# A change to a kernel

A Trainium2 kernel in raw Bass. Each change is traced through the code before it is run; then its result is given, and at the end why.

## The inputs

From the reference program:

~~~python
kernel_name = 'mk_xattn_ffn_d1_seqx_r4_1e1269'
~~~

The reference program's inputs, by name, type and shape:

~~~text
x: float32 [4, 512, 512]
ctx_512: float32 [4, 512, 128]
L0_xattn_W0: float32 [8, 128, 64]
L0_xattn_a_self0: float32 [8, 64]
L0_xattn_a_neigh0: float32 [8, 64]
L0_xattn_b0: float32 [8, 64]
L0_xattn_W1: float32 [8, 512, 64]
L0_xattn_a_self1: float32 [8, 64]
L0_xattn_a_neigh1: float32 [8, 64]
L0_xattn_b1: float32 [8, 64]
L0_ffn_gate_up_proj: float32 [4, 512, 1024]
L0_ffn_down_proj: float32 [4, 512, 512]
~~~

## The kernel

This version passes the check below. Parts that the changes do not touch are left out, as marked.

~~~python
from contextlib import ExitStack
import concourse.bass as bass
from concourse import mybir
F32 = mybir.dt.float32
F32R = mybir.dt.float32r
BF16 = mybir.dt.bfloat16
I32 = mybir.dt.int32
U32 = mybir.dt.uint32
ALU = mybir.AluOpType
ACT = mybir.ActivationFunctionType
AX = mybir.AxisListType
RMAX = bass.bass_isa.ReduceOp.max
RSUM = bass.bass_isa.ReduceOp.add
P = 128
RING = 9
HEXP = 4
Q = 32
YB = 3
WARM = 28
HI, LO = 0, 1
TERMS = ((HI, HI), (HI, LO), (LO, HI))
LN_EPS = 1e-5
MASK = 1e10
ROUNDINGS = 2.0 ** -20
UNDERFLOW = 110.0
GENERAL_SIGNALS = (
# ... lines 27 to 34 left out
class General:
    def __init__(self, nc, gen, sems, bank, dram, sizes):
        self.nc, self.t, self.s, self.bank, self.dram = nc, gen, sems, bank, dram
        self.B, self.N, self.D, self.F_IN, self.H, self.FO, self.E, self.KC, self.DI = sizes
        self.loads = (4, self.KC + 3)
    def layer_no(self, b, layer):
        return b * 2 + layer
    def head_no(self, b, layer, h):
        return b * (2 * self.H) + h + layer * self.H
    def unit(self, b, layer, h, e):
        return b * (2 * self.H * self.E) + h * self.E + (layer * self.H * self.E + e)
    def chunk_no(self, b, layer, c):
        return b * (1 + self.KC) + layer + c
    def sync(self, sp):
        t, s, d, B, E, KC, H = self.t, self.s, self.dram, self.B, self.E, self.KC, self.H
# ... lines 50 to 88 left out
        t, s, B, E, nc = self.t, self.s, self.B, self.E, self.nc
# ... lines 90 to 104 left out
        t, s, B, E, KC, H, nc, bank = self.t, self.s, self.B, self.E, self.KC, self.H, self.nc, self.bank
# ... lines 106 to 154 left out
    def vector(self, dve):
        t, s, B, E, KC, H, FO = self.t, self.s, self.B, self.E, self.KC, self.H, self.FO
        nc, bank, unit = self.nc, self.bank, self.unit
# ... lines 158 to 161 left out
            def adj(e):
                return (t["x"][:, e, :].rearrange("p (g r) -> p g r", r=E),
                        t["mask"][:, e, :, :].rearrange("p r g -> p g r"), s["adj"])
# ... lines 165 to 226 left out
        with dve.Fori(0, E) as g:
            def free():
                dve.wait_ge(s["turned"], 1 + g * KC + B * (1 + KC))
# ... lines 230 to 240 left out
            for b in range(B):
                dve.wait_ge(s["down"], 1 + g * B + (b + 1))
                nc.vector.tensor_tensor(t["x"][:, b, :], t["x"][:, b, :], bank[3][:, :], ALU.add)\
                    .then_inc(s["out"], 1)
    def tensor(self, pe):
        t, s, B, E, KC, H, FO, DI = self.t, self.s, self.B, self.E, self.KC, self.H, self.FO, self.DI
        nc, bank = self.nc, self.bank
# ... lines 248 to 319 left out
def build(nc, x, ctx, W0, a_self0, a_neigh0, b0, W1, a_self1, a_neigh1, b1, gate_up, down, out,
          ctx_t, W0_t, W1_t, b0_t, b1_t, gate_up_t, down_t):
    B, N, D = x.shape
    F_IN = ctx.shape[2]
    H, _, FO = W0.shape
    E = gate_up.shape[0]
    KC = D // P
    DI = down.shape[1]
# ... lines 328 to 330 left out
    out_rows = out.rearrange("b (g e) d -> b e g d", e=E)
    ctx_rows = ctx.rearrange("b (g t) f -> b g t f", t=E)
    y_table = [nc.dram_tensor(f"y_table{b}", [N, D], F32).ap() for b in range(B)]
    f_table = [nc.dram_tensor(f"f_table{b}", [N, 1], U32).ap() for b in range(B)]
    y_rows = [table.rearrange("(g t) d -> t g d", t=E) for table in y_table]
    f_rows = [table.rearrange("(g e) o -> g (e o)", e=E) for table in f_table]
    with ExitStack() as stack:
        def sem(name):
            return stack.enter_context(nc.semaphore(name))
        def sb_in(where):
            return lambda name, shape, dt=F32: where.enter_context(nc.sbuf_tensor(name, shape, dt))
        main = ExitStack()
        sb = sb_in(main)
        x_sb = sb("x_sb", [P, B, E, D])
        acts = sb("acts", [P, 2, KC, 2, D], F32R)
        wide = sb("wide", [P, KC, 2, D], F32R)
        ring = sb("ring", [P, RING, 2, 2 * D], F32R)
# ... lines 348 to 388 left out
        inner_parts = wide
# ... lines 390 to 395 left out
        BEFORE_WIDE = B * E * D + 4 * KC * D
        BEFORE_CTX = BEFORE_WIDE + 2 * KC * D + 4 * RING * D
# ... lines 398 to 445 left out
            "down": gsb("gen_down", [P, KC, D]),
            "xn": gsb("gen_xn", [P, B, D]),
            "silu": gsb("gen_silu", [P, D]),
            "inner": gsb("gen_inner", [P, KC, B * P]),
        }
        bank = [stack.enter_context(nc.psum_tensor(f"bank{i}", [P, 512], F32)) for i in range(8)]
        Z_BANK = (0, 1, 2, 3, 4, 5, 6, 1, 4, 7, 6, 0, 4, 6, 3, 7)
        Y_BANK = (7, 0, 2, 3, 5, 1, 2, 3, 7, 5, 0, 1, 2, 6, 5, 0)
        XN_BANK = (4, 3, 3, 3, 2, 5, 3, 4)
        GATE_BANK = (4, 7, 5, 6, 2, 5, 2, 3, 3, 2, 7, 4, 6, 3, 3, 7)
        UP_BANK = (1, 2, 0, 0, 6, 0, 6, 0, 0, 6, 2, 0, 5, 6, 0, 1)
        IN_BANK = (6, 1, 1, 3)
        DOWN_BANK = (4, 7, 1, 7, 4, 7, 5, 1, 7, 1, 4, 2, 5, 4, 6, 3)
        SURE_BANK = 0
        x_loaded = [sem(f"x_loaded{b}") for b in range(B)]
        ctx_loaded = [sem(f"ctx_loaded{b}") for b in range(B)]
        w_loaded = [sem(f"w_loaded{f}") for f in range(3)]
        w0_first = sem("w0_first")
        b0_loaded = sem("b0_loaded")
        b0_made = sem("b0_made")
        b1_loaded = sem("b1_loaded")
        ring_loaded = [sem(f"ring_loaded{s}") for s in range(RING)]
        y_stored = [sem(f"y_stored{t}") for t in range(E)]
        f_stored = [sem(f"f_stored{b}") for b in range(B)]
        ff_loaded = [[sem(f"ff_loaded{b}_{v}") for v in range(2)] for b in range(B)]
        gathered = [[sem(f"gathered{b}_{v}") for v in range(2)] for b in range(B)]
        again_loaded = sem("again_loaded")
        out_stored = sem("out_stored")
# ... lines 474 to 503 left out
        xn_made = sem("xn_made")
# ... lines 505 to 508 left out
        xnT_lo = sem("xnT_lo")
        gate_done = sem("gate_done")
        up_done = sem("up_done")
        silu_made = sem("silu_made")
        in_made = sem("in_made")
        in_hi = sem("in_hi")
        first_in_lo = sem("first_in_lo")
        in_lo = sem("in_lo")
        in_lo_dve = sem("in_lo_dve")
        in_read = sem("in_read")
        in_turned = sem("in_turned")
        down_done = sem("down_done")
        out_made = sem("out_made")
        small_made = sem("small_made")
        all_made = sem("all_made")
        bound_step = sem("bound_step")
        sure_made = sem("sure_made")
        sure_counted = sem("sure_counted")
        flag_made = sem("flag_made")
        W1_v = W1.rearrange("h (c p) o -> p c h o", p=P)
        GU_v = gate_up.rearrange("e (k p) d -> e p k d", p=P)
        DN_v = down.rearrange("e (i p) d -> e p i d", p=P)
        FIRST_KINDS = (("G", 0), ("G", 1), ("G", 2), ("G", 3), ("D", 0), ("D", 1))
        KINDS = (("G", 0), ("G", 1), ("D", 0), ("G", 2), ("G", 3), ("D", 1))
        PER_E = len(KINDS)
        def kind_of(r):
            return (KINDS if r >= PER_E else FIRST_KINDS)[r % PER_E]
        def gu_ring(e, c):
            return PER_E * e + (KINDS if e else FIRST_KINDS).index(("G", c))
        def dn_ring(e, j):
            return PER_E * e + (KINDS if e else FIRST_KINDS).index(("D", j))
        R_LO_DVE = (1, 5, 6, 7, 8, 9, 10, 11, 12, 13, 14, 15, 16, 17, 18, 19, 20, 21, 22, 23)
        H_LO_DVE = (0, 1, 2, 3, 9, 10, 12, 13, 14, 15)
        IN_LO_DVE = (4, 5, 6, 7, 8, 9, 10, 11)
        BELOW_DVE = (0, 2)
        def wait_r_lo(engine, r):
            if r in R_LO_DVE:
                engine.wait_ge(r_lo_dve, R_LO_DVE.index(r) + 1)
            else:
                engine.wait_ge(r_lo, r + 1 - sum(g < r for g in R_LO_DVE))
        def wait_h_lo(engine, n):
            if n in H_LO_DVE:
                engine.wait_ge(h_lo, H_LO_DVE.index(n) + 1)
            else:
                engine.wait_ge(h_lo_pool, n + 1 - sum(g < n for g in H_LO_DVE))
        def wait_in_lo(engine, n):
            if n in IN_LO_DVE:
                engine.wait_ge(in_lo_dve, IN_LO_DVE.index(n) + 1)
            else:
                engine.wait_ge(in_lo, n - KC + 1 - sum(g < n for g in IN_LO_DVE))
        gen_sems = {name: sem("gen_" + name) for name in GENERAL_SIGNALS}
        general = General(nc, gen, gen_sems, bank, dict(
            x=x_rows, ctx=ctx_rows, W0=W0, a_self0=a_self0, a_neigh0=a_neigh0, b0=b0, W1=W1_v, a_self1=a_self1,
            a_neigh1=a_neigh1, b1=b1, gate_up=GU_v, down=DN_v, out=out), (B, N, D, F_IN, H, FO, E, KC, DI))
        def unless_sure(engine, program):
            engine.wait_ge(flag_made, 1)
            n_sure = engine.value_load(flag[0:1, 0:1])
            with engine.If(n_sure < B * N):
                engine.wait_ge(out_stored, 16 * B * E)
                program(engine)
        def unless_sure_hinted(engine, program, mark):
            engine.wait_ge(flag_made, 1)
            n_sure = engine.value_load(flag[0:1, 0:1])
            name = f"general_{nc.next_id()}"
            engine.br_lt(n_sure, B * N, on_true=name + "_run", on_false=name + "_end").branch_hint(mark)
            with nc.body(name + "_run", valid_engines=[engine.engine]):
                engine.wait_ge(out_stored, 16 * B * E)
                program(engine)
                engine.br(name + "_end")
            nc.switch_bb(name + "_end")
        block = stack.enter_context(nc.Block(no_gpsimd_drain=True))
        @block.sync
        def _(sp):
            def load_ctx(b):
                sp.dma_start(ctxT[:, b, :], ctx_t[b]).then_inc(ctx_loaded[b], 16)
            def load_b1(_):
                sp.dma_start(b1_rows[:, :], b1_t).then_inc(b1_loaded, 16)
            def load_w(f):
                sp.dma_start(wide_raw[:, 2 * f - 2:2 * f, LO, :], W1_t[f - 1]).then_inc(w_loaded[f], 16)
            def load_x(b):
                sp.dma_start(x_sb[:, b, :, :], x_rows[b]).then_inc(x_loaded[b], 16)
            def load_r(r):
                if r >= RING:
                    e, (kind, c) = (r - RING) // PER_E, kind_of(r - RING)
                    if kind == "G":
                        sp.wait_ge(up_done, KC * e + (c + 1 if e else KC))
                    elif c == 0 and e:
                        sp.wait_ge(in_read, (KC - 1) * (e - 1) + 2)
                    else:
                        sp.wait_ge(down_done, B * (e + 1))
                elif r == 6:
                    sp.wait_ge(h_done, KC * 3)
# ... lines 601 to 603 left out
                src = gate_up_t[r // PER_E, c] if kind == "G" else down_t[r // PER_E, c]
                sp.dma_start(ring_raw[:, r % RING, LO, :], src).then_inc(ring_loaded[r % RING], 16)
            def store_y(n):
                sp.wait_ge(y_made, n + 1)
                sp.dma_start(y_rows[n // E][n % E], val[:, n % E, :]).then_inc(y_stored[n % E], 16)
            def store_f(b):
                sp.wait_ge(f_made, E * (b + 1))
                sp.dma_start(f_rows[b], f_row[:, b, :]).then_inc(f_stored[b], 16)
            def move_xn(e):
                if e == 2:
                    sp.wait_ge(y_done, E * B)
                else:
                    sp.wait_ge(up_done, 2 * KC)
                sp.wait_ge(xn_blocked, B * (e - 1))
                for i in range(P // Q):
                    for q in range(P // Q):
                        src = blocks[Q * i:Q * (i + 1), :, :, :].rearrange("r (k q) b t -> r k q (b t)", q=P // Q)
                        sp.dma_start(acts_raw[Q * q:Q * (q + 1), (e - 1) % 2, :, LO, i * P:(i + 1) * P],
                                     src[:, :, q, :]).then_inc(xn_moved[e - 2], 16)
            def store_out(e, b):
                sp.wait_ge(out_made, B * e + b + 1)
                sp.dma_start(out_rows[b, e], x_sb[:, b, e, :]).then_inc(out_stored, 16)
            def again_ctx():
                for t in range(E):
                    sp.wait_ge(y_stored[t], 16 * B)
                sp.dma_start(val[:, :, :].rearrange("p b (t f) -> p b t f", t=E),
                             ctx_rows.rearrange("b g t f -> g b t f")).then_inc(again_loaded, 16)
            def again_w():
                sp.wait_ge(small_made, 1)
                sp.wait_ge(y_made, B * E)
                sp.dma_start(val[:, 0:2, :], W1_t[0]).then_inc(again_loaded, 16)
                sp.dma_start(val[:, 2:4, :], W1_t[1]).then_inc(again_loaded, 16)
                sp.dma_start(yexp[:, 0, :], W0_t).then_inc(again_loaded, 16)
                for j, a in enumerate((a_self0, a_neigh0, a_self1, a_neigh1)):
                    sp.dma_start(a_abs[:, j, :], a).then_inc(again_loaded, 16)
            def again_x(b):
                if b == 0:
                    sp.wait_ge(small_made, 6)
                else:
                    sp.wait_ge(xstat_made, E * b)
                sp.dma_start(val[:, :, :], x_rows[b]).then_inc(again_loaded, 16)
# ... lines 645 to 710 left out
            again_x(2)
            again_x(3)
            store_out(1, 2)
            store_out(1, 3)
            store_out(2, 0)
            load_r(23)
            store_out(2, 1)
            store_out(2, 2)
            store_out(2, 3)
            store_out(3, 0)
            store_out(3, 1)
            store_out(3, 2)
            store_out(3, 3)
            unless_sure(sp, general.sync)
            sp.wait_ge(out_stored, 16 * B * E)
        @block.gpsimd
        def _(pool):
            nc.gpsimd.memset(ones[:, :], 1.0).then_inc(consts_made, 1)
            nc.gpsimd.memset(ident[:, :], 0.0).then_inc(consts_made, 1)
            nc.gpsimd.memset(minus_one[:, :], -1.0).then_inc(consts_made, 1)
            nc.gpsimd.memset(rowmax[:, :], 0.0).then_inc(consts_made, 1)
            nc.gpsimd.memset(minus_half[:, :], -0.5).then_inc(consts_made, 1)
            pool.wait_ge(consts_made, 5)
            nc.gpsimd.affine_select(out=ident[:, :], in_=ident[:, :], compare_op=ALU.not_equal, fill=1.0, base=0,
                                    pattern=[[-1, P]], channel_multiplier=1).then_inc(consts_made, 1)
            def l0_parts(n, loaded, raw, parts):
                pool.wait_ge(loaded, 16)
                nc.gpsimd.tensor_copy(parts[:, HI, :], raw).then_inc(l0_hi, 1)
                pool.wait_ge(l0_hi, n + 1)
                nc.gpsimd.tensor_tensor(parts[:, LO, :], raw, parts[:, HI, :].bitcast(F32), ALU.subtract)\
                    .then_inc(l0_lo, 1)
            def w0_parts():
                pool.wait_ge(w0_first, 16)
                l0_parts(0, w_loaded[0], W0_f[:, :], W0p)
            def ctx_parts(n, b):
                l0_parts(n, ctx_loaded[b], ctxT[:, b, :], ctxp[b])
            def r_low(r):
                pool.wait_ge(r_hi, r + 1)
                nc.gpsimd.tensor_tensor(ring[:, r % RING, LO, :], ring_raw[:, r % RING, LO, :],
                                        ring[:, r % RING, HI, :].bitcast(F32), ALU.subtract).then_inc(r_lo, 1)
            def h_low(b, c):
                n = KC * b + c
                pool.wait_ge(h_hi, n + 1)
                nc.gpsimd.tensor_tensor(hT[:, b % 2, c, LO, :], hexp[:, n % HEXP, :],
                                        hT[:, b % 2, c, HI, :].bitcast(F32), ALU.subtract).then_inc(h_lo_pool, 1)
            def follow(b, e):
                pool.wait_ge(f_stored[b], 16)
                if e >= 2:
                    pool.wait_ge(ff_loaded[b][e % 2], 16)
                nc.gpsimd.indirect_dma_start(
                    out=ff_row[:, b, e:e + 1], out_offset=None, in_=f_table[b][:, :],
                    in_offset=bass.IndirectOffsetOnAxis(ap=f_row[:, b, e:e + 1], axis=0))\
                    .then_inc(ff_loaded[b][e % 2], 16)
            def gather(b, e):
                for t in range(E):
                    pool.wait_ge(y_stored[t], 16 * (b + 1))
                pool.wait_ge(ff_loaded[b][e % 2], 16 * (e // 2 + 1))
                pool.wait_ge(row_found, E * b + e + 1)
                if e >= 2:
                    pool.wait_ge(x2stat_made, B * (e - 2) + b + 1)
                nc.gpsimd.indirect_dma_start(
                    out=x_sb[:, b, e, :], out_offset=None, in_=y_table[b][:, :],
                    in_offset=bass.IndirectOffsetOnAxis(ap=ff_row[:, b, e:e + 1], axis=0),
                    compute_op=ALU.add).then_inc(gathered[b][e % 2], 16)
            def x2_inverse(e, b):
                last = b + 1 if e == 0 else b + 2
                pool.wait_ge(x2mv_made, 2 * (B * e + last))
                nc.gpsimd.tensor_tensor(rstd[:, e, b:last], veps[:, e, b:last], minus_half[:, b:last], ALU.pow)\
                    .then_inc(rstd_made, 1)
            def inner_low(e, c):
                n = KC * e + c
                pool.wait_ge(in_hi, n + 1)
                nc.gpsimd.tensor_tensor(inner_parts[:, c, LO, :], sil[:, c, :],
                                        inner_parts[:, c, HI, :].bitcast(F32), ALU.subtract).then_inc(in_lo, 1)
            def x_inverse():
                pool.wait_ge(xmv_made, B * E + 1)
                nc.gpsimd.tensor_tensor(xrstd[:, :], xveps[:, :], minus_half[:, :], ALU.pow).then_inc(xmv_made, 1)
            def all_maxima():
                pool.wait_ge(small_made, 6)
                nc.gpsimd.partition_all_reduce(allmax[:, :], rowmax[:, :], P, RMAX).then_inc(all_made, 1)
                nc.gpsimd.partition_all_reduce(allsum[:, :], rowsum[:, :], P, RSUM).then_inc(all_made, 1)
# ... lines 792 to 808 left out
            follow(1, 1)
            pool.wait_ge(xn_made, 1)
            r_low(3)
            gather(1, 0)
# ... lines 813 to 855 left out
        def _(act):
            def w_high(f):
                act.wait_ge(w_loaded[f], 16)
                nc.scalar.mul(W1p[:, 2 * f - 2:2 * f, HI, :], wide_raw[:, 2 * f - 2:2 * f, LO, :], -1.0)\
                    .then_inc(w_hi, 1)
            def r_high(r):
                act.wait_ge(ring_loaded[r % RING], 16 * (r // RING + 1))
                nc.scalar.copy(ring[:, r % RING, HI, :], ring_raw[:, r % RING, LO, :]).then_inc(r_hi, 1)
            def h_exp_of(b, c):
                n = KC * b + c
                act.wait_ge(h_done, n + 1)
                if n >= HEXP:
                    wait_h_lo(act, n - HEXP)
                nc.scalar.activation(hexp[:, n % HEXP, :], bank[Z_BANK[n]][:, :], ACT.Exp, bias=b0_col[:, c:c + 1])\
                    .then_inc(h_exp, 1)
            def h_below(b, c):
                n = KC * b + c
                act.wait_ge(h_exp, n + 1)
                nc.scalar.activation(hexp[:, n % HEXP, :], hexp[:, n % HEXP, :], ACT.Relu, bias=ones[:, 0:1],
                                     scale=-1.0).then_inc(h_rest, 1)
            def h_high(b, c):
                n = KC * b + c
                act.wait_ge(h_made, n + 1)
                if b >= 2:
                    act.wait_ge(y_done, E * (b - 1))
                if n in BELOW_DVE:
                    nc.scalar.mul(hT[:, b % 2, c, HI, :], hexp[:, n % HEXP, :], -1.0).then_inc(h_hi, 1)
                else:
                    nc.scalar.copy(hT[:, b % 2, c, HI, :], hexp[:, n % HEXP, :]).then_inc(h_hi, 1)
            def seed(n):
                if n == 0:
                    act.wait_ge(warm_done, WARM)
                    act.wait_ge(b1_loaded, 16)
                nc.scalar.activation(bank[Y_BANK[n]][:, :], b1_rows[:, :], ACT.Identity, bias=ones[:, 0:1])\
                    .then_inc(y_seeded, 1)
            def y_exp_of(n):
                act.wait_ge(y_done, n + 1)
                if n >= YB:
                    act.wait_ge(y_made, n - YB + 1)
                nc.scalar.activation(yexp[:, n % YB, :], bank[Y_BANK[n]][:, :], ACT.Exp, bias=minus_one[:, 0:1])\
                    .then_inc(y_exp, 1)
            def turned_xn(e, b):
                n = B * e + b
                act.wait_ge(xn_turned, n + 1)
                turned = bank[XN_BANK[n]][:, :].rearrange("p (k g) -> p k g", k=KC)
                if e == 0:
                    if b >= 2:
                        act.wait_ge(up_done, b - 1)
                    nc.scalar.copy(first_xnT[:, b % 2, :, HI, :], turned).then_inc(xnT_hi, 1)
                else:
                    act.wait_ge(y_done, E * (B - 1))
                    nc.scalar.copy(xnT[:, (e - 1) % 2, :, HI, b * P:(b + 1) * P], turned).then_inc(xnT_hi, 1)
            def moved_xn(e, k):
                act.wait_ge(xn_moved[e - 2], 16 * 16)
                nc.scalar.copy(xnT[:, (e - 1) % 2, k, HI, :], acts_raw[:, (e - 1) % 2, k, LO, :]).then_inc(xnT_hi, 1)
            def first_silu(b):
                act.wait_ge(gate_done, b + 1)
                if b == 1:
                    act.wait_ge(h_done, KC * B)
                if b >= 2:
                    act.wait_ge(in_turned, b - 1)
                nc.scalar.activation(first_sil[:, 1 - b % 2, :], bank[GATE_BANK[b]][:, :], ACT.Silu)\
                    .then_inc(silu_made, 1)
            def first_inner_high(b):
                act.wait_ge(in_turned, b + 1)
                if b == 0:
                    act.wait_ge(h_done, KC * B)
                if b >= 2:
                    act.wait_ge(down_done, b - 1)
                nc.scalar.copy(first_parts[:, b % 2, :, HI, :],
                               bank[IN_BANK[b]][:, :].rearrange("p (c g) -> p c g", c=KC)).then_inc(in_hi, 1)
# ... lines 927 to 939 left out
            def inner_high(e, c):
                n = KC * e + c
                act.wait_ge(in_made, n + 1)
                if e == 1:
                    act.wait_ge(y_done, E * B)
                elif c < KC - 1:
                    act.wait_ge(in_read, (KC - 1) * (e - 2) + c + 1)
                else:
                    act.wait_ge(down_done, B * e)
                nc.scalar.copy(inner_parts[:, c, HI, :], sil[:, c, :]).then_inc(in_hi, 1)
            act.dma_start(W0_f[:, 0:P], W0_t[:, 0:P]).then_inc(w0_first, 16)
            act.dma_start(b0_col[:, :], b0_t).then_inc(b0_loaded, 16)
            act.dma_start(W0_f[:, P:D], W0_t[:, P:D]).then_inc(w_loaded[0], 16)
            act.wait_ge(consts_made, 3)
            nc.scalar.activation(colsum[:, :], ones[:, :], ACT.Exp)
            act.wait_ge(b0_loaded, 16)
            nc.scalar.mul(b0_neg[:, :], b0_col[:, :], -1.0).then_inc(b0_made, 1)
            h_exp_of(0, 0)
            w_high(1)
            h_exp_of(0, 1)
            h_exp_of(0, 2)
            h_high(0, 0)
            seed(0)
            h_below(0, 1)
            h_exp_of(0, 3)
            act.wait_ge(h_made, 1)
            seed(1)
            h_high(0, 1)
            h_below(0, 3)
            act.wait_ge(h_made, 3)
            seed(2)
            w_high(2)
            act.wait_ge(h_made, 4)
            seed(3)
            h_exp_of(1, 0)
            h_high(0, 2)
# ... lines 976 to 1125 left out
        def _(dve):
            def w_low(f):
                dve.wait_ge(w_hi, f)
                cols = slice(2 * f - 2, 2 * f)
                nc.vector.scalar_tensor_tensor(W1p[:, cols, LO, :], wide_raw[:, cols, LO, :], -1.0,
                                               W1p[:, cols, HI, :].bitcast(F32), ALU.mult, ALU.subtract)\
                    .then_inc(w_lo, 1)
            def r_low(r):
                dve.wait_ge(r_hi, r + 1)
                nc.vector.tensor_tensor(ring[:, r % RING, LO, :], ring_raw[:, r % RING, LO, :],
                                        ring[:, r % RING, HI, :].bitcast(F32), ALU.subtract).then_inc(r_lo_dve, 1)
            def h_below(b, c):
                n = KC * b + c
                dve.wait_ge(h_exp, n + 1)
                nc.vector.tensor_scalar(hexp[:, n % HEXP, :], hexp[:, n % HEXP, :], 1.0, -1.0, ALU.min, ALU.add)\
                    .then_inc(h_neg, 1)
            def h_value(b, c):
                n = KC * b + c
                if n in BELOW_DVE:
                    dve.wait_ge(h_neg, BELOW_DVE.index(n) + 1)
                    nc.vector.scalar_tensor_tensor(hexp[:, n % HEXP, :], bank[Z_BANK[n]][:, :], b0_col[:, c:c + 1],
                                                   hexp[:, n % HEXP, :], ALU.add, ALU.max).then_inc(h_made, 1)
                else:
                    before = n - sum(g < n for g in BELOW_DVE)
# ... lines 1150 to 1155 left out
            def h_low(b, c):
                n = KC * b + c
                dve.wait_ge(h_hi, n + 1)
                if n in BELOW_DVE:
                    nc.vector.scalar_tensor_tensor(hT[:, b % 2, c, LO, :], hexp[:, n % HEXP, :], -1.0,
                                                   hT[:, b % 2, c, HI, :].bitcast(F32), ALU.mult, ALU.subtract)\
                        .then_inc(h_lo, 1)
                else:
                    nc.vector.tensor_tensor(hT[:, b % 2, c, LO, :], hexp[:, n % HEXP, :],
                                            hT[:, b % 2, c, HI, :].bitcast(F32), ALU.subtract).then_inc(h_lo, 1)
            def y_value(n):
                dve.wait_ge(y_exp, n + 1)
                if n >= E:
                    dve.wait_ge(y_stored[n % E], 16 * (n // E))
                nc.vector.scalar_tensor_tensor(val[:, n % E, :], yexp[:, n % YB, :], 1.0, bank[Y_BANK[n]][:, :],
                                               ALU.min, ALU.max).then_inc(y_made, 1)
            def find_top(b, e):
                if e == 0:
                    dve.wait_ge(x_loaded[b], 16)
                nc.vector.max(top8[:, b, e, :], x_sb[:, b, e, :]).then_inc(top_found, 1)
            def find_row(b, e):
                dve.wait_ge(top_found, E * b + e + 1)
                nc.vector.max_index(found[:, b, e, :], top8[:, b, e, :], x_sb[:, b, e, :]).then_inc(row_found, 1)
            def rows(b):
                dve.wait_ge(row_found, E * (b + 1))
                for e in range(E):
                    nc.vector.tensor_scalar(f_row[:, b, e:e + 1], found[:, b, e, 0:1], float(N - 1), None,
                                            ALU.min).then_inc(f_made, 1)
            def x2_stats(e, b):
                dve.wait_ge(gathered[b][e % 2], 16 * (e // 2 + 1))
                nc.vector.bn_stats(x2stat[:, e, b, :], x_sb[:, b, e, :]).then_inc(x2stat_made, 1)
            def x2_moments(e, b):
                dve.wait_ge(x2stat_made, B * e + b + 1)
                nc.vector.bn_aggr(x2mv[:, e, b, :], x2stat[:, e, b, :]).then_inc(x2mv_made, 1)
                dve.wait_ge(x2mv_made, 2 * (B * e + b) + 1)
                nc.vector.tensor_scalar(veps[:, e, b:b + 1], x2mv[:, e, b, 1:2], LN_EPS, None, ALU.add)\
                    .then_inc(x2mv_made, 1)
            def normalize(e, b):
                dve.wait_ge(rstd_made, b + 1 if e == 0 else B + 2 * (e - 1) + b // 2 + 1)
                if e == 3:
                    dve.wait_ge(xn_blocked, b + 1)
                elif e > 0:
                    dve.wait_ge(xn_turned, B * (e - 1) + b + 1)
                nc.vector.tensor_scalar(xn[:, b, :], x_sb[:, b, e, :], x2mv[:, e, b, 0:1], rstd[:, e, b:b + 1],
                                        ALU.subtract, ALU.mult).then_inc(xn_made, 1)
            def turned_low(e, b):
                n = B * e + b
                dve.wait_ge(xnT_hi, n + 1)
                turned = bank[XN_BANK[n]][:, :].rearrange("p (k g) -> p k g", k=KC)
                parts = first_xnT[:, b % 2, :, :, :] if e == 0 else xnT[:, (e - 1) % 2, :, :, b * P:(b + 1) * P]
                nc.vector.tensor_tensor(parts[:, :, LO, :], turned, parts[:, :, HI, :].bitcast(F32), ALU.subtract)\
                    .then_inc(xnT_lo, 1)
            def block_xn(e, b):
                dve.wait_ge(xn_made, B * e + b + 1)
                if e == 2:
                    dve.wait_ge(up_done, B)
                else:
                    dve.wait_ge(xn_moved[0], 16 * 16)
                nc.vector.transpose(blocks[:, :, b, :], xn[:, b, :].rearrange("p (j t) -> p j t", t=Q))\
                    .then_inc(xn_blocked, 1)
            def moved_low(e, k):
                dve.wait_ge(xnT_hi, B * e + k + 1)
                nc.vector.tensor_tensor(xnT[:, (e - 1) % 2, k, LO, :], acts_raw[:, (e - 1) % 2, k, LO, :],
                                        xnT[:, (e - 1) % 2, k, HI, :].bitcast(F32), ALU.subtract).then_inc(xnT_lo, 1)
            def first_inner(b):
                dve.wait_ge(silu_made, b + 1)
                dve.wait_ge(up_done, b + 1)
                nc.vector.tensor_tensor(first_sil[:, 1 - b % 2, :], bank[UP_BANK[b]][:, :], first_sil[:, 1 - b % 2, :],
                                        ALU.mult).then_inc(in_made, 1)
            def first_inner_low(b):
                dve.wait_ge(in_hi, b + 1)
                nc.vector.tensor_tensor(first_parts[:, b % 2, :, LO, :],
                                        bank[IN_BANK[b]][:, :].rearrange("p (c g) -> p c g", c=KC),
                                        first_parts[:, b % 2, :, HI, :].bitcast(F32), ALU.subtract)\
                    .then_inc(first_in_lo, 1)
            def inner(e, c):
                n = KC * e + c
                dve.wait_ge(silu_made, n + 1)
                dve.wait_ge(up_done, n + 1)
                dst = sil[:, c, :]
                wide_up = bank[UP_BANK[n]][:, :]
                if e >= 2:
                    dst = dst.rearrange("p (b i t) -> p b i t", b=B, t=Q)
                    wide_up = wide_up.rearrange("p (i b t) -> p b i t", b=B, t=Q)
                nc.vector.tensor_tensor(dst, wide_up, dst, ALU.mult)\
                    .then_inc(in_made, 1)
            def inner_low(e, c):
                n = KC * e + c
                dve.wait_ge(in_hi, n + 1)
                nc.vector.tensor_tensor(inner_parts[:, c, LO, :], sil[:, c, :],
                                        inner_parts[:, c, HI, :].bitcast(F32), ALU.subtract).then_inc(in_lo_dve, 1)
            def output(e, b):
                n = B * e + b
                dve.wait_ge(down_done, n + 1)
                dve.wait_ge(xn_made, n + 1)
                nc.vector.scalar_tensor_tensor(x_sb[:, b, e, :], x_sb[:, b, e, :], 1.0, bank[DOWN_BANK[n]][:, :],
                                               ALU.subtract, ALU.add).then_inc(out_made, 1)
            def ctx_maximum():
                dve.wait_ge(again_loaded, 16)
                dve.wait_ge(consts_made, 6)
                nc.vector.tensor_reduce(rowmax[:, 0:1], val[:, :, :], AX.XY, ALU.max, apply_absolute_value=True)\
                    .then_inc(small_made, 1)
            def small_maxima():
                dve.wait_ge(again_loaded, 16 * 8)
                nc.vector.tensor_reduce(rowsum[:, 0:1], yexp[:, 0, :], AX.X, ALU.max, apply_absolute_value=True)\
                    .then_inc(small_made, 1)
                nc.vector.tensor_reduce(rowsum[:, 1:1 + KC], val[:, :, :], AX.X, ALU.max, apply_absolute_value=True)\
                    .then_inc(small_made, 1)
                for layer in range(2):
                    nc.vector.tensor_reduce(rowmax[0:H, 1 + layer:2 + layer], a_abs[:, 2 * layer:2 * layer + 2, :],
                                            AX.XY, ALU.add, apply_absolute_value=True).then_inc(small_made, 1)
                nc.vector.tensor_reduce(rowmax[:, 3:4], b0_col[:, :], AX.X, ALU.max,
                                        apply_absolute_value=True).then_inc(small_made, 1)
            def x_stats(b, e):
                dve.wait_ge(again_loaded, 16 * (9 + b))
                if b == 0 and e == 0:
                    dve.wait_ge(x2mv_made, 2 * B * E)
                nc.vector.bn_stats(xstat[:, b, e, :], val[:, e, :]).then_inc(xstat_made, 1)
            def x_moments():
                dve.wait_ge(xstat_made, B * E)
                for t in range(B * E):
                    nc.vector.bn_aggr(xmv[:, t, :], xstat[:, t // E, t % E, :]).then_inc(xmv_made, 1)
                dve.wait_ge(xmv_made, B * E)
                nc.vector.tensor_scalar(xveps[:, :], xmv[:, :, 1], LN_EPS, None, ALU.add).then_inc(xmv_made, 1)
            def check_rows():
                steps = [0]
                def step(ins):
                    steps[0] += 1
                    ins.then_inc(bound_step, 1)
                    dve.wait_ge(bound_step, steps[0])
                dve.wait_ge(all_made, 2)
                step(nc.vector.tensor_tensor(bound[:, 0:1], allmax[:, 0:1], allsum[:, 0:1], ALU.mult))
                step(nc.vector.tensor_reduce(colsum[:, :], allsum[:, 1:1 + KC], AX.X, ALU.add))
                step(nc.vector.tensor_tensor(bound[:, 1:2], bound[:, 0:1], allmax[:, 1:2], ALU.mult))
                step(nc.vector.scalar_tensor_tensor(bound[:, 2:3], bound[:, 0:1], 1.0, allmax[:, 3:4],
                                                    ALU.add, ALU.add))
                step(nc.vector.tensor_tensor(bound[:, 3:4], bound[:, 2:3], colsum[:, :], ALU.mult))
                step(nc.vector.tensor_tensor(bound[:, 4:5], bound[:, 3:4], allmax[:, 2:3], ALU.mult))
                step(nc.vector.tensor_tensor(bound[:, 5:6], bound[:, 1:2], bound[:, 4:5], ALU.add))
                step(nc.vector.tensor_scalar(bound[:, 5:6], bound[:, 5:6], 2.1, UNDERFLOW, ALU.mult, ALU.add))
                tops = top8[:, :, :, :].rearrange("p b e t -> p (b e) t")
                step(nc.vector.tensor_tensor(gap[:, :], tops[:, :, 0], tops[:, :, 1], ALU.subtract))
                step(nc.vector.tensor_tensor(lead[:, :], tops[:, :, 0], xmv[:, :, 0], ALU.subtract))
                dve.wait_ge(xmv_made, B * E + 2)
                step(nc.vector.scalar_tensor_tensor(gap[:, :], gap[:, :], MASK, xrstd[:, :], ALU.mult, ALU.mult))
                step(nc.vector.tensor_tensor(lead[:, :], lead[:, :], xrstd[:, :], ALU.mult))
                step(nc.vector.tensor_scalar(lead[:, :], lead[:, :], 1.0, MASK * ROUNDINGS, ALU.add, ALU.mult))
                step(nc.vector.scalar_tensor_tensor(sure[:, :], lead[:, :], bound[:, 5:6], gap[:, :], ALU.add,
                                                    ALU.is_lt))
                nc.vector.tensor_reduce(sure_n[:, :], sure[:, :], AX.X, ALU.add).then_inc(sure_made, 1)
            def count_flag():
                dve.wait_ge(sure_counted, 1)
                nc.vector.tensor_copy(flag[:, :], bank[SURE_BANK][0:1, 0:1]).then_inc(flag_made, 1)
# ... lines 1309 to 1532 left out
            output(2, 2)
            x_stats(3, 0)
            x_stats(3, 1)
            x_stats(3, 2)
            x_stats(3, 3)
            x_moments()
            inner(3, 1)
            r_low(23)
            inner(3, 2)
            inner(3, 3)
            output(2, 3)
            check_rows()
            output(3, 0)
            output(3, 1)
            output(3, 2)
            output(3, 3)
            count_flag()
            unless_sure_hinted(dve, general.vector, mark)
        @block.tensor
        def _(pe):
            def layer0(b, c):
                n = KC * b + c
                if b >= 2:
                    if c == 0:
                        pe.wait_ge(l0_lo, 3)
                    for j, (w, v) in enumerate(TERMS):
                        last = nc.tensor.matmul(bank[Z_BANK[n]][:, :], W0p[:, w, c * P:(c + 1) * P], ctxp[b][:, v, :],
                                                start=(j == 0), stop=(j == 2))
# ... lines 1561 to 1570 left out
            def layer1_part(n, c):
                b, t = n // E, n % E
                if c == 0:
                    pe.wait_ge(y_seeded, n + 1)
                for j, (w, v) in enumerate(TERMS):
                    last = nc.tensor.matmul(bank[Y_BANK[n]][:, :], hT[:, b % 2, c, w, t * P:(t + 1) * P],
                                            W1p[:, c, v, :], start=False, stop=(c == KC - 1 and j == 2),
                                            skip_group_check=True)
                if c == KC - 1:
                    last.then_inc(y_done, 1)
            def layer1(n):
                for c in range(KC):
                    layer1_part(n, c)
            def turn_xn(e, b):
                n = B * e + b
                pe.wait_ge(xn_made, n + 1)
                for k in range(KC):
                    last = nc.tensor.transpose(bank[XN_BANK[n]][:, k * P:(k + 1) * P], xn[:, b, k * P:(k + 1) * P],
                                               ident[:, :])
                last.then_inc(xn_turned, 1)
            def first_half(b, half, done):
                pe.wait_ge(xnT_lo, b + 1)
                if b == 0:
                    for c in range(KC):
                        wait_r_lo(pe, c)
                for k in range(KC):
                    for j, (w, v) in enumerate(TERMS):
                        last = nc.tensor.matmul(bank[(UP_BANK if half else GATE_BANK)[b]][:, :],
                                                first_xnT[:, b % 2, k, w, :],
                                                ring[:, 0:KC, v, (half * KC + k) * P:(half * KC + k + 1) * P],
                                                start=(k == 0 and j == 0), stop=(k == KC - 1 and j == 2))
                last.then_inc(done, 1)
            def first_gate(b):
                first_half(b, 0, gate_done)
            def first_up(b):
                first_half(b, 1, up_done)
            def turn_inner(b):
                pe.wait_ge(in_made, b + 1)
                for c in range(KC):
                    last = nc.tensor.transpose(bank[IN_BANK[b]][:, c * P:(c + 1) * P],
                                               first_sil[:, 1 - b % 2, c * P:(c + 1) * P], ident[:, :])
                last.then_inc(in_turned, 1)
            def first_down(b):
                pe.wait_ge(first_in_lo, b + 1)
                for i in range(KC):
                    r = dn_ring(0, i // 2)
                    if b == 0 and i % 2 == 0:
                        wait_r_lo(pe, r)
                    for j, (w, v) in enumerate(TERMS):
                        last = nc.tensor.matmul(bank[DOWN_BANK[b]][:, :], first_parts[:, b % 2, i, w, :],
                                                ring[:, r % RING, v, (i % 2) * D:(i % 2 + 1) * D],
                                                start=(i == 0 and j == 0), stop=(i == KC - 1 and j == 2))
                last.then_inc(down_done, 1)
            def expert_half(e, c, half, done):
                r = gu_ring(e, c)
                if c == 0:
                    pe.wait_ge(xnT_lo, B * (e + 1))
                wait_r_lo(pe, r)
                for k in range(KC):
                    col = (half * KC + k) * P
                    for j, (w, v) in enumerate(TERMS):
                        last = nc.tensor.matmul(bank[(UP_BANK if half else GATE_BANK)[KC * e + c]][:, :],
                                                ring[:, r % RING, w, col:col + P], xnT[:, (e - 1) % 2, k, v, :],
                                                start=(k == 0 and j == 0), stop=(k == KC - 1 and j == 2))
                last.then_inc(done, 1)
            def gate(e, c):
                expert_half(e, c, 0, gate_done)
            def up(e, c):
                expert_half(e, c, 1, up_done)
            def project_down(e, i, b):
                r = dn_ring(e, i // 2)
                for j, (w, v) in enumerate(TERMS):
                    last = nc.tensor.matmul(bank[DOWN_BANK[B * e + b]][:, :], inner_parts[:, i, w, b * P:(b + 1) * P],
                                            ring[:, r % RING, v, (i % 2) * D:(i % 2 + 1) * D],
                                            start=(i == 0 and j == 0), stop=(i == KC - 1 and j == 2))
                return last
            def down_of(e, i):
                wait_r_lo(pe, dn_ring(e, i // 2))
                wait_in_lo(pe, KC * e + i)
                for b in range(B):
                    last = project_down(e, i, b)
                last.then_inc(in_read, 1)
            def last_down(e, b):
                wait_r_lo(pe, dn_ring(e, 1))
                wait_in_lo(pe, KC * e + KC - 1)
                project_down(e, KC - 1, b).then_inc(down_done, 1)
            def count_sure():
                pe.wait_ge(sure_made, 1)
                nc.tensor.matmul(bank[SURE_BANK][0:1, 0:1], sure_n[:, 0:1], ones[:, 0:1], start=True, stop=True)\
                    .then_inc(sure_counted, 1)
            mark = pe.mark_branch_hint_location()
            pe.wait_ge(warm_made, 1)
            for k in range(WARM):
                nc.tensor.matmul(bank[7 - k // 4][:, k % 4 * P:(k % 4 + 1) * P], ones_bf[:, :], ones_bf[:, :], start=(k % 4 == 0), stop=True,
                                 skip_group_check=True)\
                    .then_inc(warm_done, 1)
            pe.wait_ge(consts_made, 6)
            layer0(0, 0)
            layer0(0, 1)
# ... lines 1670 to 1804 left out
            turn_xn(1, 2)
            pe.wait_ge(out_made, 1)
            turn_xn(1, 3)
            first_up(3)
# ... lines 1809 to 1816 left out
            up(1, 1)
            pe.wait_ge(out_made, 2)
            first_down(3)
            pe.wait_ge(silu_made, 5)
# ... lines 1821 to 1825 left out
            up(1, 3)
            pe.wait_ge(out_made, 4)
            pe.wait_ge(silu_made, 6)
            down_of(1, 0)
# ... lines 1830 to 1840 left out
            up(2, 1)
            pe.wait_ge(out_made, 6)
            gate(2, 2)
            pe.wait_ge(silu_made, 10)
# ... lines 1845 to 1849 left out
            up(2, 3)
            pe.wait_ge(out_made, 7)
            up(3, 0)
            pe.wait_ge(silu_made, 11)
            pe.wait_ge(out_made, 8)
            pe.wait_ge(silu_made, 12)
            pe.wait_ge(in_made, 11)
# ... lines 1857 to 1868 left out
            up(3, 2)
            pe.wait_ge(out_made, 9)
            gate(3, 3)
            pe.wait_ge(out_made, 10)
            up(3, 3)
            pe.wait_ge(in_made, 13)
            pe.wait_ge(out_made, 11)
            pe.wait_ge(in_made, 14)
            pe.wait_ge(silu_made, 15)
            down_of(3, 0)
            down_of(3, 1)
            down_of(3, 2)
            last_down(3, 0)
            last_down(3, 1)
            last_down(3, 2)
            pe.wait_ge(in_made, 15)
            count_sure()
            last_down(3, 3)
            unless_sure_hinted(pe, general.tensor, mark)
_INS = ['x', 'ctx_512', 'L0_xattn_W0', 'L0_xattn_a_self0', 'L0_xattn_a_neigh0', 'L0_xattn_b0', 'L0_xattn_W1',
        'L0_xattn_a_self1', 'L0_xattn_a_neigh1', 'L0_xattn_b1', 'L0_ffn_gate_up_proj', 'L0_ffn_down_proj']
def _layouts(np, inputs):
    ctx, W0, W1 = (np.asarray(inputs[n]) for n in ('ctx_512', 'L0_xattn_W0', 'L0_xattn_W1'))
    gate_up, down = (np.asarray(inputs[n]) for n in ('L0_ffn_gate_up_proj', 'L0_ffn_down_proj'))
    b0, b1 = (np.asarray(inputs[n]) for n in ('L0_xattn_b0', 'L0_xattn_b1'))
    B, N, F = ctx.shape
    E, D, _ = gate_up.shape
    C = D // P
    return dict(
        ctx_t=np.ascontiguousarray(ctx.reshape(B, P, N // P, F).transpose(0, 3, 2, 1).reshape(B, F, N)),
# ... lines 1899 to 1905 left out
def kernel(**inputs):
# ... lines 1907 to 1912 left out
    for name in _INS:
        a = _np.ascontiguousarray(inputs[name])
        arrays[f"in_{name}"] = a
        args.append(nc.dram_tensor(f"in_{name}", a.shape, _mybir.dt.from_np(a.dtype), kind="ExternalInput").ap())
    shape = inputs['x'].shape
    args.append(nc.dram_tensor("out_0", shape, _mybir.dt.float32, kind="ExternalOutput").ap())
    host = _layouts(_np, inputs)
    for name, a in host.items():
        arrays[f"in_{name}"] = a
        args.append(nc.dram_tensor(f"in_{name}", a.shape, _mybir.dt.from_np(a.dtype), kind="ExternalInput").ap())
# ... lines 1923 to 1926 left out
~~~

## The check

Each version is built for the chip and then run in the instruction-level simulator with its race detector on. The run must end, and the outputs must be finite and agree with the reference within bounds. A version can fail by a data race, a semaphore race, a deadlock, NaN or inf, wrong values, a read of memory that it has not written, or a refusal by the build. The simulator fills memory that was never written with NaN and refuses most reads of bytes that still belong to an earlier tile.

## Change 1, to the kernel above

~~~diff
--- before.py
+++ after.py
@@ -455,6 +455,7 @@
         GATE_BANK = (4, 7, 5, 6, 2, 5, 2, 3, 3, 2, 7, 4, 6, 3, 3, 7)
         UP_BANK = (1, 2, 0, 0, 6, 0, 6, 0, 0, 6, 2, 0, 5, 6, 0, 1)
         IN_BANK = (6, 1, 1, 3)
+        HALVES = ((0, D // 2), (D // 2, D))
         DOWN_BANK = (4, 7, 1, 7, 4, 7, 5, 1, 7, 1, 4, 2, 5, 4, 6, 3)
         SURE_BANK = 0
         x_loaded = [sem(f"x_loaded{b}") for b in range(B)]
@@ -564,7 +565,7 @@
             engine.wait_ge(flag_made, 1)
             n_sure = engine.value_load(flag[0:1, 0:1])
             with engine.If(n_sure < B * N):
-                engine.wait_ge(out_stored, 16 * B * E)
+                engine.wait_ge(out_stored, 16 * (B * E + 1))
                 program(engine)
         def unless_sure_hinted(engine, program, mark):
             engine.wait_ge(flag_made, 1)
@@ -572,7 +573,7 @@
             name = f"general_{nc.next_id()}"
             engine.br_lt(n_sure, B * N, on_true=name + "_run", on_false=name + "_end").branch_hint(mark)
             with nc.body(name + "_run", valid_engines=[engine.engine]):
-                engine.wait_ge(out_stored, 16 * B * E)
+                engine.wait_ge(out_stored, 16 * (B * E + 1))
                 program(engine)
                 engine.br(name + "_end")
             nc.switch_bb(name + "_end")
@@ -623,6 +624,10 @@
             def store_out(e, b):
                 sp.wait_ge(out_made, B * e + b + 1)
                 sp.dma_start(out_rows[b, e], x_sb[:, b, e, :]).then_inc(out_stored, 16)
+            def store_half(h):
+                lo, hi = HALVES[h]
+                sp.wait_ge(out_made, B * E + h)
+                sp.dma_start(out_rows[B - 1, E - 1][:, lo:hi], x_sb[:, B - 1, E - 1, lo:hi]).then_inc(out_stored, 16)
             def again_ctx():
                 for t in range(E):
                     sp.wait_ge(y_stored[t], 16 * B)
@@ -720,9 +725,10 @@
             store_out(3, 0)
             store_out(3, 1)
             store_out(3, 2)
-            store_out(3, 3)
+            store_half(0)
+            store_half(1)
             unless_sure(sp, general.sync)
-            sp.wait_ge(out_stored, 16 * B * E)
+            sp.wait_ge(out_stored, 16 * (B * E + 1))
         @block.gpsimd
         def _(pool):
             nc.gpsimd.memset(ones[:, :], 1.0).then_inc(consts_made, 1)
@@ -959,8 +965,8 @@
             h_exp_of(0, 1)
             h_exp_of(0, 2)
             h_high(0, 0)
+            h_below(0, 1)
             seed(0)
-            h_below(0, 1)
             h_exp_of(0, 3)
             act.wait_ge(h_made, 1)
             seed(1)
@@ -1250,6 +1256,11 @@
                 dve.wait_ge(xn_made, n + 1)
                 nc.vector.scalar_tensor_tensor(x_sb[:, b, e, :], x_sb[:, b, e, :], 1.0, bank[DOWN_BANK[n]][:, :],
                                                ALU.subtract, ALU.add).then_inc(out_made, 1)
+            def output_half(h):
+                n, (lo, hi) = B * E - 1, HALVES[h]
+                dve.wait_ge(down_done, n + 1 + h)
+                nc.vector.scalar_tensor_tensor(x_sb[:, B - 1, E - 1, lo:hi], x_sb[:, B - 1, E - 1, lo:hi], 1.0,
+                                               bank[DOWN_BANK[n]][:, lo:hi], ALU.subtract, ALU.add).then_inc(out_made, 1)
             def ctx_maximum():
                 dve.wait_ge(again_loaded, 16)
                 dve.wait_ge(consts_made, 6)
@@ -1545,7 +1556,9 @@
             output(3, 0)
             output(3, 1)
             output(3, 2)
-            output(3, 3)
+            dve.wait_ge(xn_made, B * E)
+            output_half(0)
+            output_half(1)
             count_flag()
             unless_sure_hinted(dve, general.vector, mark)
         @block.tensor
@@ -1654,6 +1667,17 @@
                 wait_r_lo(pe, dn_ring(e, 1))
                 wait_in_lo(pe, KC * e + KC - 1)
                 project_down(e, KC - 1, b).then_inc(down_done, 1)
+            def last_half(h):
+                r, n, (lo, hi) = dn_ring(E - 1, 1), B * E - 1, HALVES[h]
+                if h == 0:
+                    wait_r_lo(pe, r)
+                    wait_in_lo(pe, KC * E - 1)
+                for j, (w, v) in enumerate(TERMS):
+                    last = nc.tensor.matmul(bank[DOWN_BANK[n]][:, lo:hi],
+                                            inner_parts[:, KC - 1, w, (B - 1) * P:B * P],
+                                            ring[:, r % RING, v, (KC - 1) % 2 * D + lo:(KC - 1) % 2 * D + hi],
+                                            start=False, stop=(h == 1 and j == 2))
+                last.then_inc(down_done, 1)
             def count_sure():
                 pe.wait_ge(sure_made, 1)
                 nc.tensor.matmul(bank[SURE_BANK][0:1, 0:1], sure_n[:, 0:1], ones[:, 0:1], start=True, stop=True)\
@@ -1883,7 +1907,8 @@
             last_down(3, 2)
             pe.wait_ge(in_made, 15)
             count_sure()
-            last_down(3, 3)
+            last_half(0)
+            last_half(1)
             unless_sure_hinted(pe, general.tensor, mark)
 _INS = ['x', 'ctx_512', 'L0_xattn_W0', 'L0_xattn_a_self0', 'L0_xattn_a_neigh0', 'L0_xattn_b0', 'L0_xattn_W1',
         'L0_xattn_a_self1', 'L0_xattn_a_neigh1', 'L0_xattn_b1', 'L0_ffn_gate_up_proj', 'L0_ffn_down_proj']
~~~

### Trace

1. The hunks, in order.
 - `HALVES = ((0, D // 2), (D // 2, D))` is a new Python constant.
 - `unless_sure` and `unless_sure_hinted` raise their `out_stored` threshold to `16 * (B * E + 1)`.
 - `store_half(h)` is new on SP: it waits on `out_made` and stores column halves of `x_sb[:, 3, 3, :]`.
 - SP's tail swaps `store_out(3, 3)` for two halves, and its last wait changes.
 - On ScalarE, `h_below(0, 1)` moves ahead of `seed(0)`.
 - `output_half(h)` is new on VectorE: it reads `bank[DOWN_BANK[15]]` by halves and writes `x_sb`.
 - VectorE's tail swaps `output(3, 3)` for a wait on `xn_made` and two halves.
 - `last_half(h)` is new on TensorE: it writes `bank[DOWN_BANK[15]]` by halves and increments `down_done`.
 - TensorE's tail swaps `last_down(3, 3)` for two halves.

2. Sizes. Four batches follow from index pairs such as `store_out(3, 3)` and from the 16-entry `DOWN_BANK` indexed by `B * e + b`. `KC` is 4, since `IN_BANK[b]` is viewed as `(k g)` with `k=KC` over 512 columns of 128. So D = 512 and the halves are 0:256 and 256:512. `n = B * E - 1 = 15`, and `DOWN_BANK[15]` is 3.

3. Does `out_stored` still reach its threshold? `store_out` ran 16 times; now it runs 15 times plus two halves, 17 DMAs of 16 each. That is 272, and `16 * (16 + 1)` is 272. The three waits that printed lines place on this semaphore all use the new total, so none passes early or hangs on the count.

4. Do the stores wait for the right output? `output(3, 2)` is the 15th increment of `out_made`. `output_half(0)` makes 16 and `output_half(1)` makes 17. `store_half(0)` waits `B * E + 0` = 16 and `store_half(1)` waits 17. Each half's DMA reads columns that have just been finished, and the other half's columns are disjoint from them. The DRAM slices `[:, lo:hi]` are disjoint too. This part holds.

5. Could the move on ScalarE block? `h_below(0, 1)` waits `h_exp` at 2, which `h_exp_of(0, 0)` and `h_exp_of(0, 1)` on the same queue raise earlier. It rewrites `hexp[:, 1, :]` and increments `h_rest`. `seed(0)` touches bank 7 (`Y_BANK[0]`) and waits on `warm_done` and `b1_loaded`. Its buffers differ from those of `h_below` but for `ones`, which both only read, and the order of `h_rest` increments among the `h_below` calls is unchanged. The swap adds no wait on a later item.

6. Are the operands of `last_half` the right slices? `dn_ring(3, 1)` is the index of `("D", 1)` in `KINDS`, which is 5, so r = 23 and the ring slot is 5. The column base is `(KC - 1) % 2 * D` = 512, giving 512:768 and 768:1024 of 1024: the same bytes as `project_down(3, 3, 3)` read. The stationary slice `(B - 1) * P:B * P` is 384:512, also the same. The waits `wait_r_lo(pe, 23)` and `wait_in_lo(pe, 15)` are made in half 0, and half 1 follows on the same queue. The product is complete over both halves: three terms each, `start=False`, added to the sums of i = 0 to 2 that `down_of` left in bank 3.

7. Is the `xn_made` wait kept? `output(3, 3)` waited `xn_made >= 16`; the tail now has `dve.wait_ge(xn_made, B * E)`, the same 16. VectorE's in-place update of `x_sb` stays behind `normalize`. The two halves on VectorE write disjoint columns, so no wait is needed between them.

8. What values does `down_done` take? It gets 12 before expert 3, then `last_down(3, 0)`, `(3, 1)` and `(3, 2)` bring it to 13, 14 and 15. `last_half(0)` raises it to 16 and `last_half(1)` to 17. `output_half(0)` waits `n + 1 + 0` = 16 and `output_half(1)` waits 17. No cycle arises from these: TensorE needs nothing from VectorE between the halves.

9. What runs on bank 3 after `down_done` reaches 16? TensorE's next instructions are the three matmuls of `last_half(1)`, whose output is `bank[3][:, 256:512]`; no wait stands before them, because the waits sit under `if h == 0`. VectorE, released at 16, runs `scalar_tensor_tensor` on `bank[3][:, 0:256]`. The columns are disjoint. Does that suffice? The Trainium skill's page "PSUM — Partial Sum Buffer" states that two engines on one bank and 32-partition quadrant at once collide, disjoint columns included: the hardware raises `PSUM_COLLISION`, and colliding reads mostly return wrong data.

10. Do the two accesses share quadrants? `bank[...][:, lo:hi]` has all 128 partitions on both sides, so all four quadrants are shared. One tensor `bank3` is one 2 KiB bank: 512 fp32. Column 256 is in the same bank, byte 1024 of 2048.

11. Could another line order them? The only edge from TensorE to VectorE ahead of `output_half(0)` is the increment on the last matmul of half 0. An edge the other way would have to be a wait in TensorE between the halves, and the printed tail has `last_half(0)` directly followed by `last_half(1)`. VectorE's wait for 17 sits behind its own half-0 read. Elsewhere TensorE does wait on VectorE's `out_made`, for example `pe.wait_ge(out_made, 10)` before `up(3, 3)`. Here the read of half 0 and the write of half 1 are unordered on every schedule, and with TensorE continuing at once they are likely to overlap in time.

12. Accumulation flags. `last_half(0)` ends with `stop=False` and VectorE then reads its columns. The skill says `last_mm` has no observable effect on hardware and that a synchronised read of a partial sum is allowed, so the numbers would not suffer from it. How the group check treats halves of a group opened over the whole bank is not visible here, and the finding does not depend on it.

13. `count_sure` and `count_flag` use bank 0, whereas the split works in bank 3. `wait_ge(sure_counted, 1)` still orders the flag read. The general path starts only after 272 on `out_stored`, past both halves.

14. Weighing. The counts, slices, stores and ScalarE swap close. The remaining fault is the VectorE read of bank 3, columns 0:256, against the TensorE writes to bank 3, columns 256:512, with no ordering either way. It is expected to be reported as a PSUM bank conflict at the end of the run. A refusal over the group flags is the less likely alternative.

Verdict before the run: it fails with a data race (chance of passing: 6 in 100).

### Result

The version failed with a data race.

~~~text
PsumBankConflict: PSUM bank conflict (core 0): DVE READ(bank3) and the earlier PE WRITE(bank3) both use PSUM bank 3, partitions 0-31, and nothing orders them: the earlier instruction is PE instruction #880 and engine DVE is only synchronized with PE instructions through #877.
Prior Instruction I-3679 :  PE Matmult out=[dt.float32@bank3_set+256:[[512, 128], [1, 256]]] in=[dt.float32r@ring_set+11008:[[18432, 128], [1, 256]], dt.float32r@wide_set+3968:[[4096, 128], [1, 128]]] start_tensor_calc=False stop_tensor_calc=True tile_size=(128, 128) tile_position=(0, 0)  update:S[down_done]++1
Current Instruction I-2000 : DVE TensorScalarPtr wait:S[down_done]>=16 out=[dt.float32@x_sb_set+7680:[[8192, 128], [1, 256]]] in=[dt.float32@x_sb_set+7680:[[8192, 128], [1, 256]], 1, dt.float32@bank3_set:[[512, 128], [1, 256]]] op0=AluOpType.subtract reverse0=False op1=AluOpType.add reverse1=False apply_transpose=False is_tensor_scalar_addr=False is_scalar_tensor_tensor=True is_tensor_tensor_scan=False negate_second_output=False  update:S[out_made]++1
~~~

## Trying a fix

Step 9 already found this: the DVE read I-2000, released by S[down_done]>=16, takes `bank3` columns 0:256 while PE's I-3679 writes from +256. PE #880 lies beyond #877, the last instruction ordered. The read must wait for 17, which also keeps the split stores.

~~~diff
--- before.py
+++ after.py
@@ -1259,5 +1259,5 @@
             def output_half(h):
                 n, (lo, hi) = B * E - 1, HALVES[h]
-                dve.wait_ge(down_done, n + 1 + h)
+                dve.wait_ge(down_done, n + 2)
                 nc.vector.scalar_tensor_tensor(x_sb[:, B - 1, E - 1, lo:hi], x_sb[:, B - 1, E - 1, lo:hi], 1.0,
                                                bank[DOWN_BANK[n]][:, lo:hi], ALU.subtract, ALU.add).then_inc(out_made, 1)
~~~

`last_half(0)` and `last_half(1)` bring `down_done` to 16 and 17, so a wait for n + 2 = 17 puts both reads after PE's last write to bank 3. TensorE waits for nothing from these reads, so no cycle arises, and `out_made` still ends at 17 for the two stores. The remaining risk is the group check: columns 0:256 receive no matmul with `stop=True` of their own. The run already got past both halves' matmuls, which makes a refusal less likely. Chance of passing: 86 in 100.

The patched version passed the check.

The pass confirms that waiting for 17 orders both reads and that the check accepts columns 0:256 without a `stop=True`; the patched version was not run on a chip. The patch cures the fault. It gives up the overlap of the half-0 read with half 1's matmuls, and keeps the split stores. "The read must wait for 17" is too strong as far as the bank conflict goes: TensorE could instead wait for `out_made` 16 between the halves, the group check left aside. "TensorE waits for nothing from these reads" is also too strong: its wait for `flag_made` in `unless_sure_hinted` is met only by `count_flag`, which VectorE issues behind both reads. That wait comes after `last_half(1)`, so there is still no cycle.

## Why change 1 failed

The deciding rule is that order is needed per bank and quadrant, not per column. It stands in the Trainium skill's "PSUM — Partial Sum Buffer" page. Before change 1 the result was not split: `project_down(...).then_inc(down_done, 1)` released VectorE after the bank's last write.

A chip would be exposed too: the page describes `PSUM_COLLISION` and mostly wrong reads if the accesses overlap in time (not run).

The trace in hindsight. Steps 9 to 11 decided it.

Step 11 is false in "The only edge from TensorE to VectorE ahead of `output_half(0)` is the increment on the last matmul of half 0": `output(3, 0)`, `output(3, 1)` and `output(3, 2)` wait for `down_done` 13, 14 and 15 before it. The wait for 16 is the latest edge, and the finding stands. Step 2 misquotes a view: `IN_BANK[b]` is rearranged as `(c g)` with `c=KC`, and `(k g)` with `k=KC` is the view of `XN_BANK`; KC = 4 does not change. Step 6 calls `dn_ring(3, 1)` the index 5 itself, but the function adds `PER_E * 3` = 18 to it, which gives its r = 23.

The recounted totals hold: 272 on `out_stored`, 17 on `out_made` and `down_done`, ring slot 5. The message's `ring_set+11008` and `wide_set+3968` confirm the slices that step 6 gives for half 1. Step 12's doubt about the group check is settled only for reads that wait for 17: the patched version passed with the halves' flags unchanged.

To carry over. When a PSUM result is split so that one engine reads the first part while TensorE writes the next, check that the parts lie in different banks or quadrants; disjoint columns of one bank still need an order.
